# A change to a kernel

A Trainium2 kernel in Tile for eight cores. Each change is traced through the code before it is run; then its result is given, and at the end why.

## The inputs

From the reference program:

~~~python
kernel_name = 'mk_prb_d1_jaxref_r4_e0f608'
~~~

The reference program's inputs, by name, type and shape, before any split over the cores:

~~~text
L0_attn_x: bfloat16 [2, 2048, 512]
L0_attn_qkv_w: bfloat16 [1536, 512]
L0_attn_qkv_norm_w: bfloat16 [512]
L0_attn_proj_w: bfloat16 [512, 512]
L0_attn_proj_norm_w: bfloat16 [512]
L0_attn_norm_w: bfloat16 [512]
L0_attn_s: bfloat16 [16]
L0_ffn_w_gate: bfloat16 [512, 8]
L0_ffn_w_gate_up: bfloat16 [8, 512, 512]
L0_ffn_w_down: bfloat16 [8, 256, 512]
L0_ffn_w_sh_gate_up: bfloat16 [512, 2048]
L0_ffn_w_sh_down: bfloat16 [1024, 512]
~~~

## The kernel

This version passes the check below. Parts that the changes do not touch are left out, as marked.

~~~python
import numpy as np
from concourse import mybir, bass
from concourse.libnrt import ArmIdentity
from concourse.kernels.custom_comms.operand import get_peer_info
BF = mybir.dt.bfloat16
F32 = mybir.dt.float32
U32 = mybir.dt.uint32
U16 = mybir.dt.uint16
A = mybir.AluOpType
AF = mybir.ActivationFunctionType
X = mybir.AxisListType.X
ET = mybir.EngineType
C0, C1, C2 = 128, 64, 320
CAP = 8 * (C0 + C1)
EPS32 = float(np.finfo(np.float32).eps)
ORD = mybir.DependencyInfo(mybir.DependencyClass.NoSync, mybir.DependencyReason.SCHED_ONLY)
DEP = mybir.DependencyInfo(mybir.DependencyClass.Sync, mybir.DependencyReason.DATA)
def input_shard_spec():
    return {"L0_attn_x": ("core_a", ("core_b", "hbm"), None)}
def kernel(tc, ins, outs):
    nc = tc.nc
    out = outs[0]
    x = ins["L0_attn_x"]
    V, S, P, T = nc.vector, nc.scalar, nc.gpsimd, nc.tensor
    tab = np.zeros((8, 16), np.float32)
    for m in range(8):
        for r in range(8):
            if r // 4 == m // 4 and r < m:
                tab[m, r] = 512.0 * (m - 1 - r)
                tab[m, 8 + r] = 1.0
    tabd = nc.inline_tensor(tab, name="prefix_tab")
    import contextlib
    with contextlib.ExitStack() as es:
        cp = es.enter_context(tc.sbuf_pool(name="const", bufs=1))
        wk = es.enter_context(tc.sbuf_pool(name="work", bufs=2))
        ps = es.enter_context(tc.psum_pool(name="ps", bufs=8))
        def bank(dt=F32, cols=512):
            t = ps.tile([128, cols], dt, name="pb")
            return t
        def after(b, *before):
            for o in before:
                tc.add_manual_dep(b.ins, o.ins.name, ORD, reason="issue order")
            return b
        xt = [cp.tile([128, 512], BF, name=f"x{i}") for i in range(4)]
        wg = cp.tile([128, 4, 8], BF, name="wg")
        sbf = cp.tile([128, 16], BF, name="sbf")
        nc.scalar.dma_start(out=sbf[:], in_=ins["L0_attn_s"][None, :].to_broadcast([128, 16]))
        for i in range(4):
            (nc.sync if i % 2 == 0 else nc.scalar).dma_start(out=xt[i][:], in_=x[0, i * 128:(i + 1) * 128, :])
        nc.scalar.dma_start(out=wg[:], in_=ins["L0_ffn_w_gate"].rearrange("(k p) e -> p k e", p=128))
        wsg = [cp.tile([128, 2, 4, 512], BF, name=f"wsg{i}", tag=f"ev{i}") for i in range(2)]
        shg = ins["L0_ffn_w_sh_gate_up"].rearrange("(k p) f -> p k f", p=128)
        def ld_wsg(i):
            nc.sync.dma_start(out=wsg[i % 2][:, i // 2], in_=shg[:, :, i * 512:(i + 1) * 512])
        pid = nc.sync.partition_id()
        wn = cp.tile([128, 2, 512], BF, name="wn")
        qkv = ins["L0_attn_qkv_w"]
        nc.sync.dma_start(out=wn[:, 0, :], in_=qkv[bass.ds(pid * 128, 128), :])
        nc.sync.dma_start(out=wn[0:64, 1, :], in_=qkv[bass.ds(pid * 64 + 1024, 64), :])
        nc.sync.dma_start(out=wn[64:128, 1, :], in_=ins["L0_attn_proj_w"][bass.ds(pid * 64, 64), :])
        nrm = cp.tile([128, 3, 4], BF, name="nrm")
        for n, key in enumerate(("L0_attn_qkv_norm_w", "L0_attn_norm_w", "L0_attn_proj_norm_w")):
            nc.sync.dma_start(out=nrm[:, n, :], in_=ins[key].rearrange("(k p) -> p k", p=128),
                                allow_slow_non_contiguous=True)
        ld_wsg(0)
        ld_wsg(2)
        ld_wsg(1)
        ld_wsg(3)
        ptab = cp.tile([128, 16], F32, name="ptab")
        nc.sync.dma_start(out=ptab[:], in_=tabd[bass.ds(pid, 1), :].to_broadcast([128, 16]))
        xg = tc.dram_tile([4096, 512], BF, name="xg")
        eo = tc.dram_tile([4096, 512], BF, name="eo")
        zero = cp.tile([128, 512], BF, name="zero", tag="s3")
        V.memset(zero[:], 0.0)
        nc.sync.dma_start(out=xg[0:CAP, :].rearrange("(n p) c -> p n c", p=128),
                          in_=zero[:].unsqueeze(1).to_broadcast([128, CAP // 128, 512]))
        wegp = [cp.tile([128, 2, 4, 512], BF, name=f"weg{e}", tag=f"wp{e}") for e in range(4)]
        weg = [wegp[e // 2][:, e % 2] for e in range(8)]
        wed = [cp.tile([128, 2, 512], BF, name=f"wed{e}") for e in range(8)]
        wsd = cp.tile([128, 8, 512], BF, name="wsd")
        for e in range(8):
            nc.sync.dma_start(out=weg[e], in_=ins["L0_ffn_w_gate_up"][e].rearrange("(k p) f -> p k f", p=128))
        ones_b = cp.tile([128, 128], BF, name="ones_b")
        V.memset(ones_b[:], 1.0)
        ident = cp.tile([128, 128], BF, name="ident")
        P.affine_select(out=ident[:], in_=ones_b[:], pattern=[[-1, 128]], compare_op=A.is_equal,
                        fill=0.0, base=0, channel_multiplier=1)
        ones_f = cp.tile([128, 128], F32, name="ones_f")
        V.memset(ones_f[:], 1.0)
        neghalf = cp.tile([128, 4], F32, name="neghalf")
        V.memset(neghalf[:], -0.5)
        diff = cp.tile([128, 128], F32, name="diff")
        P.iota(diff[:], pattern=[[1, 128]], base=0, channel_multiplier=-1, allow_small_or_imprecise_dtypes=True)
        dcl = cp.tile([128, 128], F32, name="dcl")
        P.tensor_scalar(out=dcl[:], in0=diff[:], scalar1=0.0, scalar2=None, op0=A.max)
        iota8 = cp.tile([128, 8], F32, name="iota8")
        P.iota(iota8[:], pattern=[[1, 8]], base=0, channel_multiplier=0, allow_small_or_imprecise_dtypes=True)
        iota_t = cp.tile([128, 128], F32, name="iota_t")
        P.iota(iota_t[:], pattern=[[1, 128]], base=0, channel_multiplier=0, allow_small_or_imprecise_dtypes=True)
        rev = cp.tile([128, 1], F32, name="rev")
        P.iota(rev[:], pattern=[[0, 1]], base=128, channel_multiplier=-1, allow_small_or_imprecise_dtypes=True)
        utri = cp.tile([128, 128], BF, name="utri")
        P.affine_select(out=utri[:], in_=ones_b[:], pattern=[[1, 128]], compare_op=A.is_gt,
                        fill=0.0, base=0, channel_multiplier=-1)
        pw = bank()
        for n in range(8):
            T.matmul(pw[:, 0:512], lhsT=ones_b[:], rhs=ones_b[:].unsqueeze(1).to_broadcast([128, 4, 128]), start=True, stop=True)
        st = cp.tile([128, 4, 6], F32, name="st")
        mv = cp.tile([128, 4, 2], F32, name="mv")
        ve = cp.tile([128, 4], F32, name="ve")
        rstd = cp.tile([128, 4], F32, name="rstd")
        nmr = cp.tile([128, 4], F32, name="nmr")
        for h in range(2):
            sl = slice(2 * h, 2 * h + 2)
            for i in (2 * h, 2 * h + 1):
                V.bn_stats(out=st[:, i, :], in_=xt[i][:])
                V.bn_aggr(out=mv[:, i, :], in_=st[:, i, :])
            V.tensor_scalar(out=ve[:, sl], in0=mv[:, sl, 1], scalar1=1e-5, scalar2=None, op0=A.add)
            P.tensor_tensor(out=rstd[:, sl], in0=ve[:, sl], in1=neghalf[:, sl], op=A.pow)
            V.scalar_tensor_tensor(out=nmr[:, sl], in0=mv[:, sl, 0], scalar=-1.0, in1=rstd[:, sl], op0=A.mult, op1=A.mult)
        xT = cp.tile([128, 4, 512], BF, name="xT", tag="s1")
        xnT = cp.tile([128, 4, 512], BF, name="xnT", tag="xh")
        xn = cp.tile([128, 4, 512], BF, name="xn", tag="xn")
        for i in range(4):
            pt = bank(BF, 512)
            for k in range(4):
                T.transpose(pt[:, k * 128:(k + 1) * 128], xt[i][:, k * 128:(k + 1) * 128], ident[:])
            S.copy(out=xT[:, :, i * 128:(i + 1) * 128], in_=pt[:].rearrange("p (k t) -> p k t", k=4))
        asum = cp.tile([128, 3], F32, name="asum")
        V.memset(asum[:], 0.0)
        scr = wk.tile([128, 512], BF, name="scr", bufs=1)
        for c, sl, n in ((0, slice(0, 128), 0), (1, slice(0, 64), 1), (2, slice(64, 128), 1)):
            S.activation(out=scr[sl, :], in_=wn[sl, n, :], func=AF.Abs, accum_out=asum[sl, c:c + 1])
        sums = cp.tile([128, 8, 3], F32, name="sums")
        W = cp.tile([128, 8, 4, 256], BF, name="W")
        inv = {ArmIdentity(k, n=128).logical: ArmIdentity(k, n=128).pa for k in range(128)}
        wes = contextlib.ExitStack()
        cw = wes.enter_context(tc.collective(replica_groups=[list(range(8))], shared_outs=[sums[:], W[:]], sems=2))
        inc = cw.remote_dma_broadcast_einops(sums[:], asum[:], remote_sem=cw.sems[0], repeat="R p f -> S p R f")
        cw.wait_inc(cw.sems[0], inc, acquire=[sums[:]])
        nrmf = cp.tile([128, 3, 4], F32, name="nrmf")
        P.tensor_copy(out=nrmf[:], in_=nrm[:])
        wsc = cp.tile([128, 4, 4], F32, name="wsc")
        P.tensor_copy(out=wsc[:, :, 0:3], in_=nrmf[:, 0, :].unsqueeze(2).to_broadcast([128, 4, 3]))
        P.tensor_tensor(out=wsc[:, :, 3], in0=nrmf[:, 1, :], in1=nrmf[:, 2, :], op=A.mult)
        wm = cp.tile([128, 2], F32, name="wm")
        thr = cp.tile([128, 4], F32, name="thr")
        def quant_mean():
            pm = bank()
            T.matmul(pm[:, 0:24], lhsT=ones_f[:], rhs=sums[:].rearrange("p r c -> p (r c)"), start=True, stop=True)
            V.tensor_reduce(out=wm[:, 0:1], in_=pm[:, 0:24].rearrange("p (r c) -> p r c", c=3)[:, :, 0:2],
                            axis=mybir.AxisListType.XY, op=A.add)
            V.tensor_reduce(out=wm[:, 1:2], in_=pm[:, 2:24:3], axis=X, op=A.add)
            for n, no in ((0, 1536), (1, 512)):
                V.tensor_scalar(out=wm[:, n:n + 1], in0=wm[:, n:n + 1], scalar1=1.0 / (no * 512), scalar2=1e-5,
                                op0=A.mult, op1=A.max)
            for m in range(2):
                V.tensor_scalar(out=thr[:, m:m + 1], in0=wm[:, 0:1], scalar1=0.5 - m, scalar2=None, op0=A.mult)
                V.tensor_copy(out=thr[0:64, 2 + m:3 + m], in_=thr[0:64, m:m + 1])
                V.tensor_scalar(out=thr[64:128, 2 + m:3 + m], in0=wm[64:128, 1:2], scalar1=0.5 - m, scalar2=None, op0=A.mult)
        def quant_out():
            pt = bank(BF, 1024)
            ptv = pt[:].rearrange("p (k n c) -> p k n c", k=4, n=4)
            for n in range(2):
                ta = wk.tile([128, 512], BF, name="ta")
                tb = wk.tile([128, 512], BF, name="tb")
                V.tensor_scalar(out=ta[:], in0=wn[:, n, :], scalar1=thr[:, 2 * n:2 * n + 1], scalar2=None, op0=A.is_gt)
                V.tensor_scalar(out=tb[:], in0=wn[:, n, :], scalar1=thr[:, 2 * n + 1:2 * n + 2], scalar2=None, op0=A.is_lt)
                V.tensor_tensor(out=ta[:], in0=ta[:], in1=tb[:], op=A.subtract)
                for k in range(4):
                    T.transpose(pt[:, k * 256 + n * 128:k * 256 + (n + 1) * 128], ta[:, k * 128:(k + 1) * 128], ident[:])
            wt = cp.tile([128, 4, 4, 64], BF, name="wt")
            V.tensor_tensor(out=wt[:], in0=ptv, in1=wsc[:].unsqueeze(3).to_broadcast([128, 4, 4, 64]), op=A.mult)
            winc = cw.remote_dma_broadcast_einops(W[:].rearrange("p r k c -> p r (k c)"), wt[:].rearrange("p k n c -> p (k n c)"),
                                                  remote_sem=cw.sems[1], repeat="R p f -> S p R f")
            cw.wait_inc(cw.sems[1], winc, acquire=[W[:]])
        for i in range(4):
            V.tensor_scalar(out=xn[:, i, :], in0=xt[i][:], scalar1=rstd[:, i:i + 1], scalar2=nmr[:, i:i + 1],
                            op0=A.mult, op1=A.add)
            pt = bank(BF, 512)
            for k in range(4):
                T.transpose(pt[:, k * 128:(k + 1) * 128], xn[:, i, k * 128:(k + 1) * 128], ident[:])
            V.tensor_copy(out=xnT[:, :, i * 128:(i + 1) * 128], in_=pt[:].rearrange("p (k t) -> p k t", k=4))
        pr = bank()
        for i in range(4):
            for k in range(4):
                T.matmul(pr[:, i * 8:(i + 1) * 8], lhsT=xT[:, k, i * 128:(i + 1) * 128], rhs=wg[:, k, :],
                         start=(k == 0), stop=(k == 3))
        prc = bank()
        for k in range(4):
            T.matmul(prc[:, 0:8], lhsT=ones_b[:], rhs=wg[:, k, :], start=(k == 0), stop=(k == 3))
        wgs = cp.tile([128, 8], F32, name="wgs")
        V.tensor_copy(out=wgs[:], in_=prc[:, 0:8])
        lg = cp.tile([128, 4, 8], F32, name="lg")
        mx = cp.tile([128, 4, 8], F32, name="mx")
        mi = cp.tile([128, 4, 8], U32, name="mi")
        mif = cp.tile([128, 4, 2], F32, name="mif")
        for i in range(4):
            t1 = wk.tile([128, 8], F32, name="t1")
            V.tensor_scalar(out=t1[:], in0=wgs[:], scalar1=nmr[:, i:i + 1], scalar2=None, op0=A.mult)
            V.scalar_tensor_tensor(out=lg[:, i, :], in0=pr[:, i * 8:(i + 1) * 8], scalar=rstd[:, i:i + 1],
                                   in1=t1[:], op0=A.mult, op1=A.add)
            V.max_with_indices(out_max=mx[:, i, :], out_indices=mi[:, i, :], in_=lg[:, i, :])
        V.tensor_copy(out=mif[:], in_=mi[:, :, 0:2])
        nsb = cp.tile([128, 16], F32, name="nsb")
        V.tensor_scalar(out=nsb[:], in0=sbf[:], scalar1=-1.0, scalar2=None, op0=A.mult)
        nsp = cp.tile([128, 4], F32, name="nsp")
        for j in range(4):
            V.tensor_copy(out=nsp[32 * j:32 * j + 32, :], in_=nsb[32 * j:32 * j + 32, j:16:4])
        mask = cp.tile([128, 4, 4, 128], BF, name="mask")
        for j in range(4):
            for g in range(4):
                S.activation(out=mask[:, j, g, :], in_=dcl[:], func=AF.Exp, scale=nsb[:, 4 * g + j:4 * g + j + 1])
        for j in range(4):
            P.affine_select(out=mask[:, j, :, :], in_=mask[:, j, :, :], pattern=[[0, 4], [1, 128]],
                            compare_op=A.is_ge, fill=0.0, base=0, channel_multiplier=-1)
        lamt = cp.tile([128, 4, 128], BF, name="lamt")
        for g in range(4):
            S.activation(out=lamt[:, g, :], in_=iota_t[:], func=AF.Exp, scale=nsp[:, g:g + 1])
        earg = cp.tile([128, 64], F32, name="earg")
        P.tensor_scalar(out=earg[:, 0:16], in0=nsb[:], scalar1=rev[:, 0:1], scalar2=None, op0=A.mult)
        for n in range(4):
            P.tensor_scalar(out=earg[:, 16 + 4 * n:20 + 4 * n], in0=nsp[:], scalar1=128.0 * n, scalar2=None, op0=A.mult)
        P.tensor_tensor(out=earg[:, 32:64].rearrange("p (r g) -> p r g", g=4),
                        in0=ptab[:, 0:8].unsqueeze(2).to_broadcast([128, 8, 4]),
                        in1=nsp[:].unsqueeze(1).to_broadcast([128, 8, 4]), op=A.mult)
        eexp = cp.tile([128, 64], F32, name="eexp")
        S.activation(out=eexp[:], in_=earg[:], func=AF.Exp)
        coef = cp.tile([128, 8, 4], F32, name="coef")
        P.tensor_tensor(out=coef[:], in0=eexp[:, 32:64].rearrange("p (r g) -> p r g", g=4),
                        in1=ptab[:, 8:16].unsqueeze(2).to_broadcast([128, 8, 4]), op=A.mult)
        lrev = eexp[:, 0:16]
        def lamn(n):
            return eexp[:, 16 + 4 * n:20 + 4 * n]
        acts = cp.tile([128, 8, 512], BF, name="acts", tag="acts")
        lastg = [None]
        def shared_gu(f):
            b, c = divmod(f, 4)
            pg, pu = bank(), bank()
            for k in range(4):
                lastg[0] = T.matmul(pg[:], lhsT=wsg[b][:, 0, k, c * 128:(c + 1) * 128], rhs=xnT[:, k, :], start=(k == 0), stop=(k == 3))
            for k in range(4):
                T.matmul(pu[:], lhsT=wsg[b][:, 1, k, c * 128:(c + 1) * 128], rhs=xnT[:, k, :], start=(k == 0), stop=(k == 3))
            sg = wk.tile([128, 512], BF, name="sg")
            S.activation(out=sg[:], in_=pg[:], func=AF.Silu)
            V.tensor_tensor(out=acts[:, f, :], in0=sg[:], in1=pu[:], op=A.mult)
        shared_gu(0)
        oh = cp.tile([128, 4, 2, 8], F32, name="oh")
        V.tensor_tensor(out=oh[:], in0=mif[:].unsqueeze(3).to_broadcast([128, 4, 2, 8]),
                        in1=iota8[:].unsqueeze(1).unsqueeze(1).to_broadcast([128, 4, 2, 8]), op=A.is_equal)
        sel = cp.tile([128, 4, 8], BF, name="sel")
        V.tensor_tensor(out=sel[:], in0=oh[:, :, 0, :], in1=oh[:, :, 1, :], op=A.add)
        selc = cp.tile([128, 5, 8], BF, name="selc")
        V.memset(selc[:, 0, :], 0.0)
        for i in range(4):
            V.tensor_tensor(out=selc[:, i + 1, :], in0=selc[:, i, :], in1=sel[:, i, :], op=A.add)
        prk = bank()
        ptr = T.matmul(prk[:, 0:32], lhsT=utri[:], rhs=sel[:].rearrange("p i e -> p (i e)"), start=True, stop=False)
        T.matmul(prk[:, 0:32], lhsT=ones_b[:], rhs=selc[:, 0:4, :].rearrange("p i e -> p (i e)"), start=False, stop=True)
        T.matmul(prk[:, 32:40], lhsT=ones_b[:], rhs=selc[:, 4, :], start=True, stop=True)
        steps = cp.tile([128, 3, 8], F32, name="steps")
        V.tensor_scalar(out=steps[:, 0, :], in0=iota8[:], scalar1=float(C0), scalar2=None, op0=A.mult)
        V.tensor_scalar(out=steps[:, 1, :], in0=iota8[:], scalar1=float(C1 - C0), scalar2=float(8 * C0 - C0), op0=A.mult, op1=A.add)
        V.tensor_scalar(out=steps[:, 2, :], in0=iota8[:], scalar1=float(C2 - C1), scalar2=float(8 * C1 - C1), op0=A.mult, op1=A.add)
        rk = cp.tile([128, 4, 8], F32, name="rk")
        rr = cp.tile([128, 4, 8], F32, name="rr")
        rv = prk[:, 0:32].rearrange("p (i e) -> p i e", i=4)
        def stp(n):
            return steps[:, n, :].unsqueeze(1).to_broadcast([128, 4, 8])
        with tc.high_priority():
# ... lines 271 to 276 left out
            posf = cp.tile([128, 4, 2], F32, name="posf")
            V.tensor_reduce(out=posf[:], in_=oh[:], axis=X, op=A.add)
            pos = cp.tile([128, 8], U32, name="pos")
            V.tensor_copy(out=pos[:], in_=posf[:].rearrange("p i n -> p (i n)"))
            posc = cp.tile([128, 8], U32, name="posc")
            V.tensor_scalar(out=posc[:], in0=posf[:].rearrange("p i n -> p (i n)"), scalar1=float(CAP - 1), scalar2=None, op0=A.min)
        cmax = cp.tile([128, 1], F32, name="cmax")
        V.tensor_reduce(out=cmax[:], in_=prk[:, 32:40], axis=X, op=A.max)
        ovf = cp.tile([128, 1], U32, name="ovf")
        V.tensor_scalar(out=ovf[:], in0=cmax[:], scalar1=float(C0 + C1), scalar2=None, op0=A.is_gt)
        scat = []
        for i in range(4):
            for n in range(2):
                b = P.indirect_dma_start(out=xg[:, :], out_offset=bass.IndirectOffsetOnAxis(ap=pos[:, 2 * i + n:2 * i + n + 1], axis=0),
                                         in_=xn[:, i, :], in_offset=None)
                for o in scat:
                    tc.declare_no_dep(b.ins, o.ins, reason="rows of one dispatch are distinct")
                scat.append(b)
        after(ptr, lastg[0])
        quant_mean()
        shared_gu(1)
        quant_out()
        for f in range(2, 8):
            shared_gu(f)
        wes.close()
        dl = cp.tile([128, 4], F32, name="dl")
        V.tensor_tensor(out=dl[:], in0=mx[:, :, 0], in1=mx[:, :, 1], op=A.subtract)
        th = cp.tile([128, 4], F32, name="th")
        S.activation(out=th[:], in_=dl[:], func=AF.Tanh, scale=0.5)
        w12 = cp.tile([128, 2, 4], F32, name="w12")
        P.tensor_scalar(out=w12[:, 0, :], in0=th[:], scalar1=0.5, scalar2=0.5, op0=A.mult, op1=A.add)
        P.tensor_scalar(out=w12[:, 1, :], in0=th[:], scalar1=-0.5, scalar2=0.5, op0=A.mult, op1=A.add)
        nrm2 = cp.tile([128, 4, 2], BF, name="nrm2")
        P.memset(nrm2[:], 1.0)
        P.tensor_tensor(out=nrm2[:, :, 1], in0=nrmf[:, 1, :], in1=nrmf[:, 1, :], op=A.mult)
        csq = cp.tile([128, 4], F32, name="csq")
        V.tensor_tensor(out=csq[:], in0=rstd[:], in1=rstd[:], op=A.mult)
        V.tensor_tensor(out=csq[:], in0=csq[:], in1=mv[:, :, 1], op=A.mult)
        V.tensor_scalar(out=csq[:], in0=csq[:], scalar1=EPS32, scalar2=None, op0=A.add)
        V.reciprocal(out=csq[:], in_=csq[:])
        qT = cp.tile([128, 4, 512], BF, name="qT", tag="qT")
        qlT = cp.tile([128, 4, 512], BF, name="qlT")
        kT = cp.tile([128, 4, 512], BF, name="kT", tag="kT")
        vn = cp.tile([128, 4, 512], BF, name="vn")
        kl = cp.tile([128, 4, 512], BF, name="kl", tag="s3")
        for g in range(4):
            pq = bank()
            for k in range(4):
                T.matmul(pq[:], lhsT=W[:, 4 + g, k, 0:128], rhs=xnT[:, k, :],
                         start=(k == 0), stop=(k == 3))
            S.copy(out=kT[:, g, :], in_=pq[:])
        for i in range(4):
            pv = bank()
            for k in range(4):
                T.matmul(pv[:], lhsT=xnT[:, k, i * 128:(i + 1) * 128], rhs=W[:, :, k, 128:192],
                         start=(k == 0), stop=(k == 3))
            S.activation(out=vn[:, i, :], in_=pv[:], func=AF.Copy, scale=csq[:, i:i + 1])
        Lst = cp.tile([128, 5, 4, 32], F32, name="Lst")
        P.memset(Lst[:, 0, :, :], 0.0)
# ... lines 336 to 351 left out
        for i in range(4):
# ... lines 353 to 356 left out
            tmp = wk.tile([128, 4, 32], F32, name="tmp")
# ... lines 358 to 362 left out
        Fst = cp.tile([128, 128], F32, name="Fst")
        V.tensor_copy(out=Fst[:], in_=Lst[:, 4, :, :].rearrange("p g e -> p (g e)"))
        Sall = cp.tile([128, 8, 128], F32, name="Sall")
# ... lines 366 to 368 left out
        def after_scatter(b):
            for o in scat:
                tc.add_manual_dep(b.ins, o.ins.name, DEP, reason="dispatch rows")
            return b
        xl = []
        def expert_in(p):
            xm = wk.tile([128, 2, 512], BF, name="xm")
            xo = wk.tile([128, 512], BF, name="xo")
            after_scatter(nc.sync.dma_start(out=xm[:], in_=xg[2 * p * C0:(2 * p + 2) * C0, :].rearrange("(e s) c -> s e c", e=2)))
            xl.append(after_scatter(nc.sync.dma_start(out=xo[:], in_=xg[8 * C0 + 2 * p * C1:8 * C0 + (2 * p + 2) * C1, :])))
            xgT = wk.tile([128, 4, 2, C0 + C1], BF, name="xgT")
            pt = bank(BF, 1024)
            for k in range(4):
                for e in range(2):
                    T.transpose(pt[:, (2 * k + e) * 128:(2 * k + e + 1) * 128], xm[:, e, k * 128:(k + 1) * 128], ident[:])
            S.copy(out=xgT[:, :, :, 0:C0], in_=pt[:].rearrange("p (k e s) -> p k e s", k=4, e=2))
            pt = bank(BF, 512)
            for k in range(4):
                T.transpose(pt[:, k * 128:(k + 1) * 128], xo[:, k * 128:(k + 1) * 128], ident[:])
            V.tensor_copy(out=xgT[:, :, :, C0:C0 + C1], in_=pt[:].rearrange("p (k e s) -> p k e s", k=4, e=2))
            return xgT
        def expert_gu(e, xgT, act):
            pg, pu = bank(), bank()
            for dst, c in ((pg, 0), (pu, 256)):
                for f in range(2):
                    for k in range(4):
                        T.matmul(dst[:, f * 192:(f + 1) * 192], lhsT=weg[e][:, k, c + f * 128:c + (f + 1) * 128],
                                 rhs=xgT[:, k, e % 2, :], start=(k == 0), stop=(k == 3))
            sg = wk.tile([128, 2, 192], BF, name="sge")
            S.activation(out=sg[:], in_=pg[:, 0:384].rearrange("p (f s) -> p f s", f=2), func=AF.Silu)
            V.tensor_tensor(out=act[:, e % 2, :, :], in0=sg[:], in1=pu[:, 0:384].rearrange("p (f s) -> p f s", f=2), op=A.mult)
        def expert_down(e, act, em):
            po = bank()
            for f in range(2):
                T.matmul(po[:], lhsT=act[:, e % 2, f, 0:C0], rhs=wed[e][:, f, :], start=(f == 0), stop=(f == 1))
            (S.copy if e % 2 == 0 else V.tensor_copy)(out=em[:, e % 2, :], in_=po[:])
        def expert_store(p, act, em):
            nc.sync.dma_start(out=eo[2 * p * C0:(2 * p + 2) * C0, :].rearrange("(e s) c -> s e c", e=2), in_=em[:])
            po = bank()
            for e in range(2):
                for f in range(2):
                    T.matmul(po[64 * e:64 * e + 64, :], lhsT=act[:, e, f, C0:C0 + C1], rhs=wed[2 * p + e][:, f, :],
                             start=(f == 0), stop=(f == 1), skip_group_check=True)
            eov = wk.tile([128, 512], BF, name="eov", bufs=1)
            S.copy(out=eov[:], in_=po[:])
            nc.sync.dma_start(out=eo[8 * C0 + 2 * p * C1:8 * C0 + (2 * p + 2) * C1, :], in_=eov[:])
        def pair_bufs():
            return (wk.tile([128, 2, 2, C0 + C1], BF, name="act"), wk.tile([128, 2, 512], BF, name="em"))
        Sin = cp.tile([128, 4, 32], F32, name="Sin")
        oTw = cp.tile([128, 4, 512], BF, name="oTw", tag="xn")
        osq = cp.tile([128, 4, 512], BF, name="osq", tag="s2")
        dsb = cp.tile([128, 16, 128], BF, name="dsb", tag="xh")
        sbds = [dsb[:, 4 * i:4 * i + 4] for i in range(4)]
        def attn_in():
            sm = cp.tile([128, 8, 4, 32], F32, name="sm", tag="s3")
# ... lines 424 to 427 left out
            for i in range(4):
                sbd = sbds[i]
                sx = wk.tile([128, 4, 32], F32, name="sx", bufs=1)
# ... lines 431 to 434 left out
        def scores(i):
# ... lines 436 to 443 left out
            for j in range(4):
                pp = wk.tile([128, 4, 128], BF, name=f"pp{j}", bufs=2)
# ... lines 446 to 452 left out
        m3 = cp.tile([128, 2], F32, name="m3")
        kz = cp.tile([128, 1], F32, name="kz")
        cz = cp.tile([128, 4], F32, name="cz")
        asc = cp.tile([128, 4], F32, name="asc")
        zz = cp.tile([128, 4], F32, name="zz")
        def asc_const():
            V.tensor_tensor(out=m3[:, 0:1], in0=wm[:, 0:1], in1=wm[:, 0:1], op=A.mult)
            V.tensor_tensor(out=m3[:, 0:1], in0=m3[:, 0:1], in1=wm[:, 0:1], op=A.mult)
            V.tensor_tensor(out=m3[:, 0:1], in0=m3[:, 0:1], in1=m3[:, 0:1], op=A.mult)
            V.tensor_scalar(out=cz[:], in0=csq[:], scalar1=m3[:, 0:1], scalar2=1.0 / 32.0, op0=A.mult, op1=A.mult)
            V.reciprocal(out=cz[:], in_=cz[:])
            V.tensor_tensor(out=kz[:], in0=wm[:, 1:2], in1=wm[:, 1:2], op=A.mult)
            V.reciprocal(out=kz[:], in_=kz[:])
            V.tensor_scalar(out=cz[:], in0=cz[:], scalar1=1e-6 * EPS32, scalar2=kz[:, 0:1], op0=A.mult, op1=A.mult)
            V.tensor_scalar(out=kz[:], in0=kz[:], scalar1=1.0 / 512, scalar2=None, op0=A.mult)
        def attn(i, pts):
            tk = slice(i * 128, (i + 1) * 128)
            po = bank()
# ... lines 471 to 479 left out
            S.copy(out=oTw[:, :, tk], in_=po[:].rearrange("p (g t) -> p g t", g=4))
        def attn_norm(i):
            tk = slice(i * 128, (i + 1) * 128)
            pss = bank()
            for g in range(4):
                T.matmul(pss[:, 0:2], lhsT=osq[:, g, tk], rhs=nrm2[:, g, :], start=(g == 0), stop=(g == 3))
            V.tensor_copy(out=zz[:, i:i + 1], in_=pss[:, 1:2])
            V.scalar_tensor_tensor(out=zz[:, i:i + 1], in0=pss[:, 0:1], scalar=EPS32, in1=zz[:, i:i + 1], op0=A.mult, op1=A.add)
            V.tensor_scalar(out=zz[:, i:i + 1], in0=zz[:, i:i + 1], scalar1=kz[:, 0:1], scalar2=cz[:, i:i + 1],
                            op0=A.mult, op1=A.add)
            P.tensor_tensor(out=asc[:, i:i + 1], in0=zz[:, i:i + 1], in1=neghalf[:, 0:1], op=A.pow)
        def shared_down(i):
            pf = bank()
            for f in range(8):
                T.matmul(pf[:], lhsT=acts[:, f, i * 128:(i + 1) * 128], rhs=wsd[:, f, :], start=(f == 0), stop=False)
            return pf
        xg0 = expert_in(0)
        xg1 = expert_in(1)
        P.memset(dsb[:], 0.0)
        for e in range(8):
            after(nc.sync.dma_start(out=wed[e][:], in_=ins["L0_ffn_w_down"][e].rearrange("(k p) f -> p k f", p=128)), xl[-1])
        after(nc.sync.dma_start(out=wsd[:], in_=ins["L0_ffn_w_sh_down"].rearrange("(k p) f -> p k f", p=128)), xl[-1])
        b0 = pair_bufs()
        expert_gu(0, xg0, b0[0])
# ... lines 504 to 507 left out
        with tc.If(rov > 0):
            fp0, fp1 = bank(), bank()
            fpt = fp0[:, 0:256].bitcast(BF)
            fbx = cp.tile([128, 4, 512], BF, name="fbx", tag="s1")
            fb = cp.tile([128, 8, 512], BF, name="fb", tag="ev2")
            acct = cp.tile([128, 4, 512], F32, name="acct", tag="ev1")
            ecur = cp.tile([128, 1], F32, name="ecur")
            V.memset(ecur[:], 0.0)
            for i in range(4):
                V.tensor_scalar(out=fb[:, 6, :], in0=xt[i][:], scalar1=rstd[:, i:i + 1], scalar2=nmr[:, i:i + 1],
                                op0=A.mult, op1=A.add)
                for k in range(4):
                    T.transpose(fpt[:, k * 128:(k + 1) * 128], fb[:, 6, k * 128:(k + 1) * 128], ident[:])
                V.tensor_copy(out=fbx[:, :, i * 128:(i + 1) * 128], in_=fpt.rearrange("p (k t) -> p k t", k=4))
                V.tensor_copy(out=acct[:, i, :], in_=xt[i][:])
            with tc.For_i(0, 8) as e:
                cb = wk.tile([128, 4], F32, name="cb", bufs=1)
                ca = wk.tile([128, 4], F32, name="ca", bufs=1)
# ... lines 526 to 549 left out
        wdg = cp.tile([128, 8, 128], BF, name="wdg", tag="wdg")
# ... lines 551 to 582 left out
        every = [cp.tile([128, 8, 512], BF, name=f"every{i}", tag=("ev0", "wp0", "ev2", "wp1")[i]) for i in range(4)]
        cc = es.enter_context(tc.collective(replica_groups=[list(range(8))],
                                            shared_outs=[e[:] for e in every], sems=4))
        gtt = cp.tile([128, 8, 512], BF, name="gtt", tag="ev1")
        fint = cp.tile([128, 4, 512], BF, name="fint", tag="wp2")
        def gather(i):
            for n in range(2):
                P.indirect_dma_start(out=gtt[:, 2 * i + n, :], out_offset=None, in_=eo[:, :],
                                     in_offset=bass.IndirectOffsetOnAxis(ap=posc[:, 2 * i + n:2 * i + n + 1], axis=0))
        base = cp.tile([128, 4, 512], F32, name="base", tag="wp3")
        def project(i):
            pj = bank()
            for g in range(4):
                T.matmul(pj[:], lhsT=oTw[:, g, i * 128:(i + 1) * 128], rhs=W[:, :, g, 192:256], start=(g == 0), stop=(g == 3))
            V.scalar_tensor_tensor(out=base[:, i, :], in0=pj[:], scalar=asc[:, i:i + 1], in1=xt[i][:], op0=A.mult, op1=A.add)
        def combine(i, pf):
            for n in range(2):
                T.matmul(pf[:], lhsT=wdg[:, 2 * i + n, :], rhs=gtt[:, 2 * i + n, :], start=False, stop=(n == 1))
            V.tensor_tensor(out=fint[:, i, :], in0=base[:, i, :], in1=pf[:], op=A.add)
# ... lines 602 to 641 left out
~~~

## The check

Each version is built for the chip and then run in the instruction-level simulator with its race detector on. The run must end, and the outputs must be finite and agree with the reference within bounds. A version can fail by a data race, a semaphore race, a deadlock, NaN or inf, wrong values, a read of memory that it has not written, or a refusal by the build. The simulator fills memory that was never written with NaN and refuses most reads of bytes that still belong to an earlier tile. Tile gives a tile its slot at its first write; tiles of one tag take their slots in the order in which the code first writes them, while other ready work may be reordered; a deadlock over slots is found when the kernel is built.

## Change 1, to the kernel above

~~~diff
--- before.py
+++ after.py
@@ -44,42 +44,39 @@
         xt = [cp.tile([128, 512], BF, name=f"x{i}") for i in range(4)]
         wg = cp.tile([128, 4, 8], BF, name="wg")
         sbf = cp.tile([128, 16], BF, name="sbf")
+        wn = cp.tile([128, 2, 512], BF, name="wn")
+        qkv = ins["L0_attn_qkv_w"]
+        nc.sync.dma_start(out=xt[0][:], in_=x[0, 0:128, :])
+        for i in range(1, 4):
+            nc.scalar.dma_start(out=xt[i][:], in_=x[0, i * 128:(i + 1) * 128, :])
+        pid = nc.sync.partition_id()
+        nc.sync.dma_start(out=wn[:, 0, :], in_=qkv[bass.ds(pid * 128, 128), :])
+        nc.sync.dma_start(out=wn[0:64, 1, :], in_=qkv[bass.ds(pid * 64 + 1024, 64), :])
+        nc.sync.dma_start(out=wn[64:128, 1, :], in_=ins["L0_attn_proj_w"][bass.ds(pid * 64, 64), :])
+        nc.scalar.dma_start(out=wg[:], in_=ins["L0_ffn_w_gate"].rearrange("(k p) e -> p k e", p=128))
         nc.scalar.dma_start(out=sbf[:], in_=ins["L0_attn_s"][None, :].to_broadcast([128, 16]))
-        for i in range(4):
-            (nc.sync if i % 2 == 0 else nc.scalar).dma_start(out=xt[i][:], in_=x[0, i * 128:(i + 1) * 128, :])
-        nc.scalar.dma_start(out=wg[:], in_=ins["L0_ffn_w_gate"].rearrange("(k p) e -> p k e", p=128))
         wsg = [cp.tile([128, 2, 4, 512], BF, name=f"wsg{i}", tag=f"ev{i}") for i in range(2)]
         shg = ins["L0_ffn_w_sh_gate_up"].rearrange("(k p) f -> p k f", p=128)
         def ld_wsg(i):
-            nc.sync.dma_start(out=wsg[i % 2][:, i // 2], in_=shg[:, :, i * 512:(i + 1) * 512])
-        pid = nc.sync.partition_id()
-        wn = cp.tile([128, 2, 512], BF, name="wn")
-        qkv = ins["L0_attn_qkv_w"]
-        nc.sync.dma_start(out=wn[:, 0, :], in_=qkv[bass.ds(pid * 128, 128), :])
-        nc.sync.dma_start(out=wn[0:64, 1, :], in_=qkv[bass.ds(pid * 64 + 1024, 64), :])
-        nc.sync.dma_start(out=wn[64:128, 1, :], in_=ins["L0_attn_proj_w"][bass.ds(pid * 64, 64), :])
+            return nc.sync.dma_start(out=wsg[i % 2][:, i // 2], in_=shg[:, :, i * 512:(i + 1) * 512])
+        ld_wsg(0)
+        ld_wsg(2)
         nrm = cp.tile([128, 3, 4], BF, name="nrm")
         for n, key in enumerate(("L0_attn_qkv_norm_w", "L0_attn_norm_w", "L0_attn_proj_norm_w")):
             nc.sync.dma_start(out=nrm[:, n, :], in_=ins[key].rearrange("(k p) -> p k", p=128),
-                                allow_slow_non_contiguous=True)
-        ld_wsg(0)
-        ld_wsg(2)
-        ld_wsg(1)
-        ld_wsg(3)
-        ptab = cp.tile([128, 16], F32, name="ptab")
-        nc.sync.dma_start(out=ptab[:], in_=tabd[bass.ds(pid, 1), :].to_broadcast([128, 16]))
+                              allow_slow_non_contiguous=True)
         xg = tc.dram_tile([4096, 512], BF, name="xg")
         eo = tc.dram_tile([4096, 512], BF, name="eo")
         zero = cp.tile([128, 512], BF, name="zero", tag="s3")
         V.memset(zero[:], 0.0)
-        nc.sync.dma_start(out=xg[0:CAP, :].rearrange("(n p) c -> p n c", p=128),
-                          in_=zero[:].unsqueeze(1).to_broadcast([128, CAP // 128, 512]))
         wegp = [cp.tile([128, 2, 4, 512], BF, name=f"weg{e}", tag=f"wp{e}") for e in range(4)]
         weg = [wegp[e // 2][:, e % 2] for e in range(8)]
         wed = [cp.tile([128, 2, 512], BF, name=f"wed{e}") for e in range(8)]
         wsd = cp.tile([128, 8, 512], BF, name="wsd")
-        for e in range(8):
-            nc.sync.dma_start(out=weg[e], in_=ins["L0_ffn_w_gate_up"][e].rearrange("(k p) f -> p k f", p=128))
+        def ld_weg(e):
+            return nc.sync.dma_start(out=weg[e], in_=ins["L0_ffn_w_gate_up"][e].rearrange("(k p) f -> p k f", p=128))
+        def ld_wed(e):
+            return nc.sync.dma_start(out=wed[e][:], in_=ins["L0_ffn_w_down"][e].rearrange("(k p) f -> p k f", p=128))
         ones_b = cp.tile([128, 128], BF, name="ones_b")
         V.memset(ones_b[:], 1.0)
         ident = cp.tile([128, 128], BF, name="ident")
@@ -121,23 +118,34 @@
         xT = cp.tile([128, 4, 512], BF, name="xT", tag="s1")
         xnT = cp.tile([128, 4, 512], BF, name="xnT", tag="xh")
         xn = cp.tile([128, 4, 512], BF, name="xn", tag="xn")
-        for i in range(4):
-            pt = bank(BF, 512)
-            for k in range(4):
-                T.transpose(pt[:, k * 128:(k + 1) * 128], xt[i][:, k * 128:(k + 1) * 128], ident[:])
-            S.copy(out=xT[:, :, i * 128:(i + 1) * 128], in_=pt[:].rearrange("p (k t) -> p k t", k=4))
-        asum = cp.tile([128, 3], F32, name="asum")
-        V.memset(asum[:], 0.0)
-        scr = wk.tile([128, 512], BF, name="scr", bufs=1)
-        for c, sl, n in ((0, slice(0, 128), 0), (1, slice(0, 64), 1), (2, slice(64, 128), 1)):
-            S.activation(out=scr[sl, :], in_=wn[sl, n, :], func=AF.Abs, accum_out=asum[sl, c:c + 1])
-        sums = cp.tile([128, 8, 3], F32, name="sums")
+        def transpose2(src, dst, h, copy):
+            pt = bank(BF, 1024)
+            for m in range(2):
+                for k in range(4):
+                    T.transpose(pt[:, (m * 4 + k) * 128:(m * 4 + k + 1) * 128], src(2 * h + m, k), ident[:])
+            return copy(out=dst[:, :, h * 256:(h + 1) * 256].rearrange("p k (m t) -> p m k t", m=2),
+                        in_=pt[:].rearrange("p (m k t) -> p m k t", m=2, k=4))
+        asum = cp.tile([128, 2], F32, name="asum")
+        scr = wk.tile([128, 512], BF, name="scr", tag="xo")
+        for n in range(2):
+            ab = S.activation(out=scr[:], in_=wn[:, n, :], func=AF.Abs, accum_out=asum[:, n:n + 1])
+        sums = cp.tile([128, 8, 2], F32, name="sums")
         W = cp.tile([128, 8, 4, 256], BF, name="W")
         inv = {ArmIdentity(k, n=128).logical: ArmIdentity(k, n=128).pa for k in range(128)}
         wes = contextlib.ExitStack()
         cw = wes.enter_context(tc.collective(replica_groups=[list(range(8))], shared_outs=[sums[:], W[:]], sems=2))
         inc = cw.remote_dma_broadcast_einops(sums[:], asum[:], remote_sem=cw.sems[0], repeat="R p f -> S p R f")
         cw.wait_inc(cw.sems[0], inc, acquire=[sums[:]])
+        def held(b, *before):
+            for o in before:
+                tc.add_manual_dep(b.ins, o.ins.name, DEP, reason="behind a send")
+            return b
+        held(ld_wsg(1), ab)
+        ld_wsg(3)
+        ptab = cp.tile([128, 16], F32, name="ptab")
+        nc.sync.dma_start(out=ptab[:], in_=tabd[bass.ds(pid, 1), :].to_broadcast([128, 16]))
+        ld_weg(0)
+        ld_weg(1)
         nrmf = cp.tile([128, 3, 4], F32, name="nrmf")
         P.tensor_copy(out=nrmf[:], in_=nrm[:])
         wsc = cp.tile([128, 4, 4], F32, name="wsc")
@@ -147,10 +155,11 @@
         thr = cp.tile([128, 4], F32, name="thr")
         def quant_mean():
             pm = bank()
-            T.matmul(pm[:, 0:24], lhsT=ones_f[:], rhs=sums[:].rearrange("p r c -> p (r c)"), start=True, stop=True)
-            V.tensor_reduce(out=wm[:, 0:1], in_=pm[:, 0:24].rearrange("p (r c) -> p r c", c=3)[:, :, 0:2],
-                            axis=mybir.AxisListType.XY, op=A.add)
-            V.tensor_reduce(out=wm[:, 1:2], in_=pm[:, 2:24:3], axis=X, op=A.add)
+            T.matmul(pm[:, 0:8], lhsT=ones_f[:], rhs=sums[:, :, 0], start=True, stop=True)
+            T.matmul(pm[:, 8:16], lhsT=ones_f[0:64, :], rhs=sums[0:64, :, 1], start=True, stop=True)
+            T.matmul(pm[:, 16:24], lhsT=ones_f[64:128, :], rhs=sums[64:128, :, 1], start=True, stop=True)
+            V.tensor_reduce(out=wm[:, 0:1], in_=pm[:, 0:16], axis=X, op=A.add)
+            V.tensor_reduce(out=wm[:, 1:2], in_=pm[:, 16:24], axis=X, op=A.add)
             for n, no in ((0, 1536), (1, 512)):
                 V.tensor_scalar(out=wm[:, n:n + 1], in0=wm[:, n:n + 1], scalar1=1.0 / (no * 512), scalar2=1e-5,
                                 op0=A.mult, op1=A.max)
@@ -170,17 +179,23 @@
                 for k in range(4):
                     T.transpose(pt[:, k * 256 + n * 128:k * 256 + (n + 1) * 128], ta[:, k * 128:(k + 1) * 128], ident[:])
             wt = cp.tile([128, 4, 4, 64], BF, name="wt")
-            V.tensor_tensor(out=wt[:], in0=ptv, in1=wsc[:].unsqueeze(3).to_broadcast([128, 4, 4, 64]), op=A.mult)
+            wte = V.tensor_tensor(out=wt[:], in0=ptv, in1=wsc[:].unsqueeze(3).to_broadcast([128, 4, 4, 64]), op=A.mult)
             winc = cw.remote_dma_broadcast_einops(W[:].rearrange("p r k c -> p r (k c)"), wt[:].rearrange("p k n c -> p (k n c)"),
                                                   remote_sem=cw.sems[1], repeat="R p f -> S p R f")
             cw.wait_inc(cw.sems[1], winc, acquire=[W[:]])
-        for i in range(4):
-            V.tensor_scalar(out=xn[:, i, :], in0=xt[i][:], scalar1=rstd[:, i:i + 1], scalar2=nmr[:, i:i + 1],
-                            op0=A.mult, op1=A.add)
-            pt = bank(BF, 512)
-            for k in range(4):
-                T.transpose(pt[:, k * 128:(k + 1) * 128], xn[:, i, k * 128:(k + 1) * 128], ident[:])
-            V.tensor_copy(out=xnT[:, :, i * 128:(i + 1) * 128], in_=pt[:].rearrange("p (k t) -> p k t", k=4))
+            held(nc.sync.dma_start(out=xg[0:CAP, :].rearrange("(n p) c -> p n c", p=128),
+                                   in_=zero[:].unsqueeze(1).to_broadcast([128, CAP // 128, 512])), wte)
+            ld_weg(2)
+            ld_weg(3)
+            for e in range(4):
+                ld_wed(e)
+        for h in range(2):
+            transpose2(lambda i, k: xt[i][:, k * 128:(k + 1) * 128], xT, h, S.copy)
+        for h in range(2):
+            for i in (2 * h, 2 * h + 1):
+                V.tensor_scalar(out=xn[:, i, :], in0=xt[i][:], scalar1=rstd[:, i:i + 1], scalar2=nmr[:, i:i + 1],
+                                op0=A.mult, op1=A.add)
+            transpose2(lambda i, k: xn[:, i, k * 128:(k + 1) * 128], xnT, h, V.tensor_copy)
         pr = bank()
         for i in range(4):
             for k in range(4):
@@ -202,38 +217,9 @@
                                    in1=t1[:], op0=A.mult, op1=A.add)
             V.max_with_indices(out_max=mx[:, i, :], out_indices=mi[:, i, :], in_=lg[:, i, :])
         V.tensor_copy(out=mif[:], in_=mi[:, :, 0:2])
-        nsb = cp.tile([128, 16], F32, name="nsb")
-        V.tensor_scalar(out=nsb[:], in0=sbf[:], scalar1=-1.0, scalar2=None, op0=A.mult)
-        nsp = cp.tile([128, 4], F32, name="nsp")
-        for j in range(4):
-            V.tensor_copy(out=nsp[32 * j:32 * j + 32, :], in_=nsb[32 * j:32 * j + 32, j:16:4])
-        mask = cp.tile([128, 4, 4, 128], BF, name="mask")
-        for j in range(4):
-            for g in range(4):
-                S.activation(out=mask[:, j, g, :], in_=dcl[:], func=AF.Exp, scale=nsb[:, 4 * g + j:4 * g + j + 1])
-        for j in range(4):
-            P.affine_select(out=mask[:, j, :, :], in_=mask[:, j, :, :], pattern=[[0, 4], [1, 128]],
-                            compare_op=A.is_ge, fill=0.0, base=0, channel_multiplier=-1)
-        lamt = cp.tile([128, 4, 128], BF, name="lamt")
-        for g in range(4):
-            S.activation(out=lamt[:, g, :], in_=iota_t[:], func=AF.Exp, scale=nsp[:, g:g + 1])
-        earg = cp.tile([128, 64], F32, name="earg")
-        P.tensor_scalar(out=earg[:, 0:16], in0=nsb[:], scalar1=rev[:, 0:1], scalar2=None, op0=A.mult)
-        for n in range(4):
-            P.tensor_scalar(out=earg[:, 16 + 4 * n:20 + 4 * n], in0=nsp[:], scalar1=128.0 * n, scalar2=None, op0=A.mult)
-        P.tensor_tensor(out=earg[:, 32:64].rearrange("p (r g) -> p r g", g=4),
-                        in0=ptab[:, 0:8].unsqueeze(2).to_broadcast([128, 8, 4]),
-                        in1=nsp[:].unsqueeze(1).to_broadcast([128, 8, 4]), op=A.mult)
-        eexp = cp.tile([128, 64], F32, name="eexp")
-        S.activation(out=eexp[:], in_=earg[:], func=AF.Exp)
-        coef = cp.tile([128, 8, 4], F32, name="coef")
-        P.tensor_tensor(out=coef[:], in0=eexp[:, 32:64].rearrange("p (r g) -> p r g", g=4),
-                        in1=ptab[:, 8:16].unsqueeze(2).to_broadcast([128, 8, 4]), op=A.mult)
-        lrev = eexp[:, 0:16]
-        def lamn(n):
-            return eexp[:, 16 + 4 * n:20 + 4 * n]
         acts = cp.tile([128, 8, 512], BF, name="acts", tag="acts")
         lastg = [None]
+        lastsilu = [None]
         def shared_gu(f):
             b, c = divmod(f, 4)
             pg, pu = bank(), bank()
@@ -242,9 +228,13 @@
             for k in range(4):
                 T.matmul(pu[:], lhsT=wsg[b][:, 1, k, c * 128:(c + 1) * 128], rhs=xnT[:, k, :], start=(k == 0), stop=(k == 3))
             sg = wk.tile([128, 512], BF, name="sg")
-            S.activation(out=sg[:], in_=pg[:], func=AF.Silu)
+            lastsilu[0] = S.activation(out=sg[:], in_=pg[:], func=AF.Silu)
             V.tensor_tensor(out=acts[:, f, :], in0=sg[:], in1=pu[:], op=A.mult)
         shared_gu(0)
+        quant_mean()
+        shared_gu(1)
+        quant_out()
+        shared_gu(2)
         oh = cp.tile([128, 4, 2, 8], F32, name="oh")
         V.tensor_tensor(out=oh[:], in0=mif[:].unsqueeze(3).to_broadcast([128, 4, 2, 8]),
                         in1=iota8[:].unsqueeze(1).unsqueeze(1).to_broadcast([128, 4, 2, 8]), op=A.is_equal)
@@ -293,10 +283,7 @@
                     tc.declare_no_dep(b.ins, o.ins, reason="rows of one dispatch are distinct")
                 scat.append(b)
         after(ptr, lastg[0])
-        quant_mean()
-        shared_gu(1)
-        quant_out()
-        for f in range(2, 8):
+        for f in range(3, 8):
             shared_gu(f)
         wes.close()
         dl = cp.tile([128, 4], F32, name="dl")
@@ -314,6 +301,40 @@
         V.tensor_tensor(out=csq[:], in0=csq[:], in1=mv[:, :, 1], op=A.mult)
         V.tensor_scalar(out=csq[:], in0=csq[:], scalar1=EPS32, scalar2=None, op0=A.add)
         V.reciprocal(out=csq[:], in_=csq[:])
+        nsb = cp.tile([128, 16], F32, name="nsb")
+        V.tensor_scalar(out=nsb[:], in0=sbf[:], scalar1=-1.0, scalar2=None, op0=A.mult)
+        nsp = cp.tile([128, 4], F32, name="nsp")
+        for j in range(4):
+            V.tensor_copy(out=nsp[32 * j:32 * j + 32, :], in_=nsb[32 * j:32 * j + 32, j:16:4])
+        mask = cp.tile([128, 4, 4, 128], BF, name="mask")
+        for j in range(4):
+            da = wk.tile([128, 4, 128], F32, name="da", tag="xm")
+            V.tensor_tensor(out=da[:], in0=dcl[:].unsqueeze(1).to_broadcast([128, 4, 128]),
+                            in1=nsb[:, j:16:4].unsqueeze(2).to_broadcast([128, 4, 128]), op=A.mult)
+            after(S.activation(out=mask[:, j, :, :], in_=da[:], func=AF.Exp), lastsilu[0])
+        for j in range(4):
+            P.affine_select(out=mask[:, j, :, :], in_=mask[:, j, :, :], pattern=[[0, 4], [1, 128]],
+                            compare_op=A.is_ge, fill=0.0, base=0, channel_multiplier=-1)
+        lamt = cp.tile([128, 4, 128], BF, name="lamt")
+        da = wk.tile([128, 4, 128], F32, name="da", tag="xm")
+        V.tensor_tensor(out=da[:], in0=iota_t[:].unsqueeze(1).to_broadcast([128, 4, 128]),
+                        in1=nsp[:].unsqueeze(2).to_broadcast([128, 4, 128]), op=A.mult)
+        after(S.activation(out=lamt[:], in_=da[:], func=AF.Exp), lastsilu[0])
+        earg = cp.tile([128, 64], F32, name="earg")
+        P.tensor_scalar(out=earg[:, 0:16], in0=nsb[:], scalar1=rev[:, 0:1], scalar2=None, op0=A.mult)
+        for n in range(4):
+            P.tensor_scalar(out=earg[:, 16 + 4 * n:20 + 4 * n], in0=nsp[:], scalar1=128.0 * n, scalar2=None, op0=A.mult)
+        P.tensor_tensor(out=earg[:, 32:64].rearrange("p (r g) -> p r g", g=4),
+                        in0=ptab[:, 0:8].unsqueeze(2).to_broadcast([128, 8, 4]),
+                        in1=nsp[:].unsqueeze(1).to_broadcast([128, 8, 4]), op=A.mult)
+        eexp = cp.tile([128, 64], F32, name="eexp")
+        after(S.activation(out=eexp[:], in_=earg[:], func=AF.Exp), lastsilu[0])
+        coef = cp.tile([128, 8, 4], F32, name="coef")
+        P.tensor_tensor(out=coef[:], in0=eexp[:, 32:64].rearrange("p (r g) -> p r g", g=4),
+                        in1=ptab[:, 8:16].unsqueeze(2).to_broadcast([128, 8, 4]), op=A.mult)
+        lrev = eexp[:, 0:16]
+        def lamn(n):
+            return eexp[:, 16 + 4 * n:20 + 4 * n]
         qT = cp.tile([128, 4, 512], BF, name="qT", tag="qT")
         qlT = cp.tile([128, 4, 512], BF, name="qlT")
         kT = cp.tile([128, 4, 512], BF, name="kT", tag="kT")
@@ -496,8 +517,10 @@
         xg0 = expert_in(0)
         xg1 = expert_in(1)
         P.memset(dsb[:], 0.0)
-        for e in range(8):
-            after(nc.sync.dma_start(out=wed[e][:], in_=ins["L0_ffn_w_down"][e].rearrange("(k p) f -> p k f", p=128)), xl[-1])
+        for p in (2, 3):
+            for ld in (ld_weg, ld_wed):
+                for e in (2 * p, 2 * p + 1):
+                    after(ld(e), xl[-1])
         after(nc.sync.dma_start(out=wsd[:], in_=ins["L0_ffn_w_sh_down"].rearrange("(k p) f -> p k f", p=128)), xl[-1])
         b0 = pair_bufs()
         expert_gu(0, xg0, b0[0])
~~~

### Trace

1. The hunks, in order.
 - Loads: `xt[0]` on sync, `xt[1..3]` on scalar; `wn`, `ld_wsg(0)`, `ld_wsg(2)`, `nrm` follow on sync; `wg`, `sbf` last on scalar. The zero fill of `xg`, `ptab` and the `weg` loads leave this place; `ld_weg`, `ld_wed` are new.
 - `transpose2` uses one 1024-column BF bank for two row blocks. `asum` becomes [128, 2] without a memset, `scr` takes tag `xo`, `sums` becomes [128, 8, 2]. `held` adds Sync dependencies; `ld_wsg(1)`, `ld_wsg(3)`, `ptab`, `ld_weg(0)`, `ld_weg(1)` follow.
 - `quant_mean`: one matmul becomes three into columns 0:8, 8:16, 16:24 of `pm`.
 - `quant_out`: the zero fill is held behind `wte`, then `weg` 2, 3 and `wed` 0..3.
 - The decay block moves below `csq` and uses `da` tiles with tag `xm`; `lastsilu` orders the Exp calls.
 - `quant_mean`, `shared_gu(1)`, `quant_out`, `shared_gu(2)` move before the routing.
 - `weg` and `wed` 4..7 load after `xl[-1]`.

2. Is every load still issued once before its reader? `wsg`: 0, 2, then 1, 3. `weg`: 0, 1, then 2, 3, then 4, 5 for p = 2 and 6, 7 for p = 3. `wed`: 0..3 inside `quant_out`, 4..7 in the p loop. `wsd` keeps its line. `expert_gu(0, xg0, b0[0])` reads `weg[0]`, written after `held(ld_wsg(1), ab)`. `ptab` is now loaded before `earg`, its reader. `wn` is complete after three DMAs on partitions 0:128 of slice 0, 0:64 and 64:128 of slice 1. Nothing is left unwritten.

3. Does `asum` need its old memset? The old columns 1 and 2 were written on half the partitions each, so the other halves had to be zero. Now `accum_out=asum[:, n:n + 1]` runs for n = 0 and 1 over all 128 partitions, so both columns are written whole. `scr` is a [128, 512] BF tile written twice by one engine; `xo` has the same shape and 1 KiB. `scr` comes first in that tag and its last access is `ab`, so the slot frees.

4. Are the sums right? Column 0 holds slice 0 (128 QKV rows per core). Column 1 holds 64 QKV rows on partitions 0:64 and 64 projection rows on 64:128. The first matmul sums column 0 over all partitions, the second column 1 over `ones_f[0:64, :]`, the third over `ones_f[64:128, :]`. `pm[:, 0:16]` therefore totals the QKV weights, 8 × 192 = 1536 rows; `pm[:, 16:24]` the projection, 8 × 64 = 512 rows. These match `1536` and `512`. The arithmetic agrees.

5. Does `start=True` three times in one bank lose a partial sum? Each matmul is a whole group with `stop=True`. The Trainium skill's PSUM page says the flag clears bits, not data, so finished columns keep their values. No value is lost that way.

6. Can those three writes meet in time? The second has `lhsT=ones_f[0:64, :]` and `rhs=sums[0:64, :, 1]`: its contraction lies on partitions 0..63, the upper two row groups. The third has 64..127, the other two. Both outputs cover 128 partitions, so all four quadrants, at byte columns 32..63 and 64..95 of the single 2 KiB bank that `pm` occupies. They are consecutive on TensorE and read nothing from each other.
 The Trainium skill's tensor engine page says matmuls on differing row groups run concurrently, starting about 4 ns apart, with program order kept for start and end only. Each here has 8 moving columns, and in fp32. So the third may write while the second writes.
 The PSUM page states that different row tiles may not access one bank at the same time, and that this raises the collision error at 4 or more fp32 columns per matmul. Eight columns exceed that.

7. Does anything put an order between them? Both take `sums` after the same `cw.wait_inc(cw.sems[0], inc, acquire=[sums[:]])`. No instruction stands between them on TensorE in the code. Tile gives two TensorE instructions on one tile queue order only, which is not enough for these two row tiles in one bank. Here both come from the one `pm = bank()`. No manual dependency, such as `after` with DEP, is added. The first matmul uses all row groups, so it shares rows with each of the two and does not stand between them. The later `V.tensor_reduce` waits only after both. This conflict stays open. The scheduler might slip some other ready matmul between the pair, but no line requires it.

8. Is the other half-array use comparable? `expert_store` writes `po[64 * e:64 * e + 64, :]` with a full 128-partition contraction, so its tiles differ by column and cover disjoint partitions, which the same page allows. It is a different case.

9. Does `held` close a cycle? The sync queue reaches `ld_wsg(1)`, waiting for `ab`; `ab` needs `wn`, loaded earlier on that queue. The zero fill waits for `wte`, which needs `thr` (the exchange of `sums`), `wn`, `ident` and `wsc`; `wsc` needs `nrm`, loaded earlier. `shared_gu(0)` and `shared_gu(1)` use chunks 0 and 2, which lie in `wsg[0]`, before the hold. No core's `wt` needs a scatter, so the exchange completes. The scatters write `xg` after the zero fill, an overlap that Tile tracks. No cycle appears.

10. Does tag `xm` cycle? `da` is 4 × 128 × 4 = 2048 bytes, `xm` 2 × 512 × 2 = 2048. Five `da` tiles precede the four `xm` tiles, on two slots. The third `da` waits for the first Exp, which waits for the last Silu, f = 7. That Silu needs only matmuls and the `sg` slot, written earlier in the code. The chain runs forward. Tag `s3` keeps `zero`, then `kl`, then `sm`; `zero` ends with the fill.

11. Do `da` values agree? `nsb[:, j:16:4]` at g gives index 4g + j, the former `scale`. `lamt` uses `nsp[:, g]` likewise. `transpose2` writes block m × 4 + k and reads `"p (m k t)"`, while the destination is `dst[:, k, h * 256 + m * 128 + t]`; for h = 1, m = 1, k = 3 this is columns 384:512 from bank columns 896:1024. The values stay right. The bank is 1024 × 2 = 2048 bytes, which fits.

12. Weighing. Loads, values, slots and holds close. The pair of half-row matmuls into one `pm` bank remains: disjoint row groups, the same quadrants, nothing between them but queue order. The left-out parts of `attn`, `attn_in` and `scores` do not bear on it. How strictly the simulator times or flags two row tiles is the remaining uncertainty. The forecast is a PSUM bank conflict in `quant_mean`, reported as a race.

Verdict before the run: it fails with a data race (chance of passing: 29 in 100).

### Result

The version failed with a data race.

~~~text
concourse.bass_interp.WorkerRaceCondition: Worker process crashed during simulation: 1 (exit code 1), 2 (exit code 1), 3 (exit code 1), 5 (exit code 1), 7 (exit code 1), 8 (exit code 1)
Worker 1 raised bass_rust.PsumBankConflict: PSUM bank conflict (core 0): PE WRITE(pb_330) and the earlier PE WRITE(pb_330) both use PSUM bank 7, partitions 0-31, and nothing orders them: the earlier instruction is PE instruction #138 and engine PE is only synchronized with PE instructions through #80. PSUM collision: two Tensor Engine matmuls from different row tiles (stationary operands at SBUF partitions 0 and 64, tiling mode 64x128) write the same PSUM bank quadrant (partitions 0-127 and 0-127) without ordering. The PE array runs different row tiles of one tiling mode concurrently; on trn2  [cut]
Prior Instruction I-332 :  PE Matmult out=[dt.float32@pb_330_set+8:[[512, 128], [1, 8]]] in=[dt.float32@sums_203_set+1:[[16, 64], [2, 8]], dt.float32@ones_f_152_set:[[128, 64], [1, 128]]] start_tensor_calc=True stop_tensor_calc=True tile_size=(64, 128) tile_position=(0, 0)  layer=timed_kernel
Current Instruction I-333 :  PE Matmult out=[dt.float32@pb_330_set+16:[[512, 128], [1, 8]]] in=[dt.float32@sums_203_set+1025:[[16, 64], [2, 8]], dt.float32@ones_f_152_set+8192:[[128, 64], [1, 128]]] start_tensor_calc=True stop_tensor_calc=True tile_size=(64, 128) tile_position=(64, 0)  update:S[PE_88]+=3 layer=timed_kernel
Prior Instruction Traceback:
File "kernel.py", line 234, in kernel
quant_mean()
File "kernel.py", line 159, in quant_mean
T.matmul(pm[:, 8:16], lhsT=ones_f[0:64, :], rhs=sums[0:64, :, 1], start=True, stop=True)
Current Instruction Traceback:
File
~~~

## Trying a fix

Steps 6 and 7 found this fault: I-332 (`pm[:, 8:16]`, tile position (0, 0)) and I-333 (`pm[:, 16:24]`, position (64, 0)) both write bank 7. A repair must separate their banks; moving the third product to its own `bank()` keeps both half sums without a wait.

~~~diff
--- before.py
+++ after.py
@@ -158,7 +158,8 @@
             T.matmul(pm[:, 0:8], lhsT=ones_f[:], rhs=sums[:, :, 0], start=True, stop=True)
             T.matmul(pm[:, 8:16], lhsT=ones_f[0:64, :], rhs=sums[0:64, :, 1], start=True, stop=True)
-            T.matmul(pm[:, 16:24], lhsT=ones_f[64:128, :], rhs=sums[64:128, :, 1], start=True, stop=True)
+            pn = bank()
+            T.matmul(pn[:, 0:8], lhsT=ones_f[64:128, :], rhs=sums[64:128, :, 1], start=True, stop=True)
             V.tensor_reduce(out=wm[:, 0:1], in_=pm[:, 0:16], axis=X, op=A.add)
-            V.tensor_reduce(out=wm[:, 1:2], in_=pm[:, 16:24], axis=X, op=A.add)
+            V.tensor_reduce(out=wm[:, 1:2], in_=pn[:, 0:8], axis=X, op=A.add)
             for n, no in ((0, 1536), (1, 512)):
                 V.tensor_scalar(out=wm[:, n:n + 1], in0=wm[:, n:n + 1], scalar1=1.0 / (no * 512), scalar2=1e-5,
~~~

`pm` and `pn` are live together, so they occupy different banks, and the two row tiles no longer share one. The sums are unchanged. The extra tile takes one more turn among the eight `pb` slots; its reader needs nothing written later, so no slot cycle appears. The first and second matmuls still share `pm`, but drew no report. The main risk is a second fault, in the moved loads or the decay block, that the early stop hid. Chance of passing: 80 in 100.

The patched version passed the check.

The pass confirms that separate banks for the two half-height products remove the conflict, and that the moved loads, the holds and the decay block hide no second fault in the simulator; the patched version was not run on a chip. It cures the fault and adds no wait between the two matmuls. Separate banks were one repair, not the only one as the try put it: an explicit order between the two matmuls would also have kept them apart. It gives up one more turn of a `pb` slot. No other printed line needs the same mend.

## Why change 1 failed

The deciding rule is on the Trainium skill's PSUM page: different row tiles must not access one PSUM bank at the same time, and software has to keep them apart. Before the change, one 128-partition matmul into `pm[:, 0:24]` left `quant_mean` without row tiles.

A chip could be harmed too: that page measured a collision error for such writes at 4 or more fp32 columns per matmul, and here there are 8.

The trace in hindsight. The forecast was right, and by the real cause: steps 6 and 7 hold.

One name in step 7 is wrong: the printed `after` passes `ORD`, which is NoSync, and `held` is the helper that passes `DEP`; neither ties this pair.

Step 7's doubt about other work slipping between is settled in effect, since the message states that nothing orders the two writes. The simulator does flag two row tiles, which step 12 left uncertain. The holds and slots of steps 9 and 10 are borne out for the simulator by the patched version, which keeps them. The verdict did not rest on left-out lines.

To carry over. When a change splits one full-height matmul into matmuls over partition halves, check that the halves, being different row tiles, do not write the same 32-partition quadrant of one PSUM bank unless they are explicitly ordered, even where their output columns are disjoint. A separate bank for each half is the simple way.
